# A change to a kernel

A Trainium2 kernel in Tile for eight cores. Each change is traced through the code before it is run; then its result is given, and at the end why.

## The inputs

From the reference program:

~~~python
kernel_name = 'mk_audio_tower_d1_tok_audfeat2048_r4_d5baf7'
~~~

The reference program's inputs, by name, type and shape, before any split over the cores:

~~~text
x: bfloat16 [8, 750, 320]
L0_tok_ln_pre_g: bfloat16 [640]
L0_tok_ln_pre_b: bfloat16 [640]
L0_tok_router_w: bfloat16 [8, 640]
L0_tok_router_b: bfloat16 [8]
L0_tok_shared_w12: bfloat16 [256, 640]
L0_tok_shared_w3: bfloat16 [512, 128]
L0_tok_experts_w12: bfloat16 [8, 256, 640]
L0_tok_experts_w3: bfloat16 [8, 512, 128]
L0_tok_ln_post_g: bfloat16 [512]
L0_tok_ln_post_b: bfloat16 [512]
L0_attn_Wq: bfloat16 [2048, 512]
L0_attn_bq: bfloat16 [2048]
L0_attn_Wk: bfloat16 [512, 512]
L0_attn_bk: bfloat16 [512]
L0_attn_Wv: bfloat16 [512, 512]
L0_attn_bv: bfloat16 [512]
L0_attn_Wo: bfloat16 [512, 2048]
L0_ffn_gate_w: bfloat16 [8, 512]
L0_ffn_w_gate: bfloat16 [8, 512, 352]
L0_ffn_w_up: bfloat16 [8, 512, 352]
L0_ffn_w_down: bfloat16 [8, 352, 512]
L0_ffn_shgate_w: bfloat16 [512]
L0_ffn_shw_gate: bfloat16 [512, 704]
L0_ffn_shw_up: bfloat16 [512, 704]
L0_ffn_shw_down: bfloat16 [704, 512]
~~~

## The kernel

This version passes the check below. Parts that the changes do not touch are left out, as marked.

~~~python
from concourse import libnrt, mybir
import concourse.bass as bass
from concourse.masks import make_identity
BF = mybir.dt.bfloat16
F32 = mybir.dt.float32
F16 = mybir.dt.float16
ACT = mybir.ActivationFunctionType
ALU = mybir.AluOpType
AX = mybir.AxisListType
T = 375
NT = [128, 128, 119]
E = 8
HF = 352
HS = 704
CAP = 128
REG = 384
NS = E * REG
EP = 5
PC = E - EP
ND = EP * REG
def input_shard_spec():
    return {"x": (("core_a", "core_b", "hbm"), None, None)}
def kernel(tc, ins, outs):
# ... lines 24 to 26 left out
    with tc.sbuf_pool(name="w", bufs=1) as wp, tc.sbuf_pool(name="c", bufs=1) as cp, \
            tc.sbuf_pool(name="s", bufs=2) as sp, tc.psum_pool(name="ps", bufs=1) as psp, \
            tc.tile_pool(name="dram", bufs=1, space=bass.MemoryType.DRAM) as dp:
        def bank(tag, bufs, shape, dt):
            t = psp.tile([128, 512 if dt == F32 else 1024], dt, name=tag, tag=tag, bufs=bufs)
            f = 1
            for v in shape[1:]:
                f *= v
            t = t[0:shape[0], 0:f]
            return t.rearrange("p (a b) -> p a b", a=shape[1]) if len(shape) == 3 else t
        def mm(shape, dt=F32):
            return bank("mm", 4, shape, dt)
        def acct(shape, dt=F32):
            return bank("acc", 3, shape, dt)
        def sm(shape, dt=F32):
            return bank("sm", 1, shape, dt)
        aw = tc.alloc_tile_pool(name="aw", bufs=1)
        tp = tc.alloc_tile_pool(name="tok", bufs=1)
        def after(inst, dep):
            tc.add_manual_dep(inst.ins, dep.ins.name, mybir.DependencyInfo(mybir.DependencyClass.Sync, mybir.DependencyReason.DATA),
                              reason="order")
        def order(inst, dep):
            tc.add_manual_dep(inst.ins, dep.ins.name, mybir.DependencyInfo(mybir.DependencyClass.NoSync, mybir.DependencyReason.SCHED_ONLY),
                              reason="order")
        pid = nc.partition_id()
        idb = cp.tile([128, 128], BF, name="idb")
        make_identity(nc, idb[:])
        idh = cp.tile([128, 128], F16, name="idh")
        make_identity(nc, idh[:])
        mhalf = cp.tile([128, 1], F32, name="mhalf")
        nc.vector.memset(mhalf[:], -0.5)
        ones = cp.tile([128, 128], BF, name="ones")
        nc.vector.memset(ones[:], 1.0)
        dum = cp.tile([128, 1], F32, name="dum")
        nc.scalar.activation(out=dum[:], in_=mhalf[:], func=ACT.Silu)
        pwm = bank("sm", 1, [128, 512], F32)
        def warm_up(c, w, dep=None):
            for v in range(c):
                m_ = (nc.tensor.matmul(pwm[:, 0:w * 128], lhsT=ones[:], rhs=ones[:].unsqueeze(1).to_broadcast([128, w, 128]), start=True, stop=True))
                if dep is not None and v == 0:
                    after(m_, dep)
        warm_up(12, 4)
        xt = tp.tile([128, 3, 640], BF, name="xt")
# ... lines 70 to 74 left out
        rows = cp.tile([10, 128], BF, name="rows")
        rowb = cp.tile([16, 128], BF, name="rowb")
        rw = cp.tile([8, 640], BF, name="rw")
        rb_bc = cp.tile([128, 8], BF, name="rb_bc")
        gw = cp.tile([9, 512], BF, name="gw")
        pg = cp.tile([128, 512], BF, name="pg")
        pb = cp.tile([128, 512], BF, name="pb")
        bk = cp.tile([128, 512], BF, name="bk")
        bvb = cp.tile([128, 512], BF, name="bvb")
# ... lines 84 to 86 left out
        w12T = tp.tile([128, 5, 9 * 256], BF, name="w12T")
        w3T = tp.tile([128, 1, 9 * 512], BF, name="w3T")
        wkT = aw.tile([128, 4, 512], BF, name="wkT")
        wvT = aw.tile([128, 4, 512], BF, name="wvT")
        wqT = aw.tile([128, 4, 2048], BF, name="wqT")
        woT = aw.tile([128, 16, 512], BF, name="woT")
        wgf = wp.tile([128, 4 * E * HF + 32], BF, name="wg")
        wuf = wp.tile([128, 4 * E * HF + 32], BF, name="wu")
        nc.vector.memset(wgf[:, 4 * E * HF:], 0.0)
        nc.vector.memset(wuf[:, 4 * E * HF:], 0.0)
        wg = wgf[:, 0:4 * E * HF].rearrange("p (k e h) -> p k e h", k=4, e=E)
        wu = wuf[:, 0:4 * E * HF].rearrange("p (k e h) -> p k e h", k=4, e=E)
        swg = wp.tile([128, 4, 768], BF, name="swg")
        swu = wp.tile([128, 4, 640], BF, name="swu")
        swd = wp.tile([128, 6, 512], BF, name="swd")
        nc.sync.dma_start_transpose(out=w12T[:, :, 2048:2304], in_=ins["L0_tok_shared_w12"][:, :])
        xT = tp.tile([128, 5, 384], BF, name="xT", tag="xa")
# ... lines 104 to 127 left out
        def load_gu(v):
            k = v // 2
            wt, nm = ((wg, "L0_ffn_w_gate"), (wu, "L0_ffn_w_up"))[v % 2]
            return nc.sync.dma_start(out=wt[:, k, :, :], in_=ins[nm][:, k * 128:(k + 1) * 128, :].rearrange("e p h -> p e h"))
        last_stat = [None, None]
        def stats(src_chunks, n, eps, dep=None):
            st = sp.tile([128, len(src_chunks), 6], F32, name="st", bufs=3)
            for c, a in enumerate(src_chunks):
                bs = nc.vector.bn_stats(out=st[:n, c, :], in_=a)
                if dep is not None:
                    after(bs, dep)
            mv = sp.tile([128, 2], F32, name="mv", bufs=3)
            nc.vector.bn_aggr(out=mv[:n, :], in_=st[:n])
            rs = sp.tile([128, 1], F32, name="rs", bufs=3)
            last_stat[0] = nc.vector.tensor_scalar_add(rs[:n], mv[:n, 1:2], eps)
            last_stat[1] = nc.gpsimd.tensor_tensor(out=rs[:n], in0=rs[:n], in1=mhalf[:n], op=ALU.pow)
            return mv, rs
        def normalize(dst, src, mv, rs, n):
            return nc.vector.tensor_scalar(out=dst, in0=src, scalar1=mv[:n, 0:1], scalar2=rs[:n, 0:1],
                                           op0=ALU.subtract, op1=ALU.mult)
        def normalize_act(dst, src, mv, rs, n):
            nm = sp.tile([128, 1], F32, name="nm", bufs=3)
            nc.gpsimd.tensor_scalar(out=nm[:n], in0=mv[:n, 0:1], scalar1=rs[:n, 0:1], scalar2=-1.0, op0=ALU.mult, op1=ALU.mult)
            nc.scalar.activation(out=dst, in_=src, func=ACT.Identity, scale=rs[:n, 0:1], bias=nm[:n, 0:1])
        colv = cp.tile([128, 10], F32, name="colv")
        bq1 = cp.tile([128, 16], F32, name="bq1")
        nbq = cp.tile([128, 16], F32, name="nbq")
        bqc = cp.tile([128, 16], F32, name="bqc")
        rwT = cp.tile([128, 5, 8], BF, name="rwT")
        gwT = cp.tile([128, 4, 9], BF, name="gwT")
        nxT = tp.tile([128, 5, 384], F16, name="nxT")
        n16 = cp.tile([128, 3, 640], F16, name="n16", tag="hn")
        combT = cp.tile([16, 384], F16, name="combT")
        ln = cp.tile([128, 3, 512], F16, name="ln")
        sel = cp.tile([16, 8, 128], BF, name="sel")
        c1 = cp.tile([128, 8], F32, name="c1")
        c0 = cp.tile([128, 8], F32, name="c0")
        prs = cp.tile([128, 4, 32], F32, name="prs")
        mvs, rss = [], []
        def pre_ln(i, dep=None):
            mv, rs = stats([xt[:, i, 0:320], xt[:, i, 320:640]], 128, 1e-6, dep)
            mvs.append(mv)
            rss.append(rs)
            return normalize(n16[:, i, :], xt[:, i, :], mv, rs, 128)
        pre_ln(0)
        norm1 = pre_ln(1)
        tri = cp.tile([128, 128], BF, name="tri")
        nc.gpsimd.affine_select(out=tri[:], in_=ones[:], compare_op=ALU.is_gt, fill=0.0, base=0,
                                pattern=[[1, 128]], channel_multiplier=-1)
        iota8 = cp.tile([128, 8], F32, name="iota8")
        nc.gpsimd.iota(iota8[:], pattern=[[1, 8]], base=0, channel_multiplier=0, allow_small_or_imprecise_dtypes=True)
        xg = dp.tile([NS, 512], F16, name="xg")
        yd = dp.tile([ND, 512], BF, name="yd")
        p = mm([128, 10], BF)
        nc.tensor.transpose(p[:], rows[:], idb[0:10, 0:10])
        nc.scalar.copy(colv[:], p[:])
        p = mm([128, 5, 8], BF)
        for k in range(5):
            nc.tensor.transpose(p[:, k, :], rw[:, k * 128:(k + 1) * 128], idb[0:8, 0:8])
        nc.scalar.copy(rwT[:], p[:])
        rgb = cp.tile([128, 2, 5, 8], F32, name="rgb")
        rg = cp.tile([128, 5, 32], BF, name="rg")
        for v in range(2):
            nc.gpsimd.tensor_tensor(out=rgb[:, v], in0=rwT[:], in1=colv[:, v * 5:v * 5 + 5].unsqueeze(2).to_broadcast([128, 5, 8]), op=ALU.mult)
            nc.gpsimd.tensor_copy(rg[:, :, v * 16:v * 16 + 8], rgb[:, v])
            last_rg = nc.gpsimd.tensor_tensor(out=rg[:, :, v * 16 + 8:v * 16 + 16], in0=rgb[:, v], in1=rg[:, :, v * 16:v * 16 + 8], op=ALU.subtract)
        id2 = cp.tile([16, 8], BF, name="id2")
        after(nc.gpsimd.tensor_tensor(out=id2[:], in0=idb[0:16, 0:8], in1=idb[0:16, 8:16], op=ALU.add), last_rg)
        nc.gpsimd.tensor_copy(sel[:], id2[:].unsqueeze(2).to_broadcast([16, 8, 128]))
        def pre_T(k, i0, i1):
            p = (acct if k < 3 else mm)([128, (i1 - i0) * 128], F16)
            for i in range(i0, i1):
                nc.tensor.transpose(p[:, (i - i0) * 128:(i - i0 + 1) * 128], n16[:, i, k * 128:(k + 1) * 128], idh[:])
            dst = nxT[:, k, i0 * 128:i1 * 128]
            if k % 2 == 1:
                return nc.scalar.activation(out=dst, in_=p[:], func=ACT.Identity, scale=colv[:, k:k + 1], bias=colv[:, 5 + k:6 + k])
            else:
                return nc.vector.tensor_scalar(out=dst, in0=p[:], scalar1=colv[:, k:k + 1], scalar2=colv[:, 5 + k:6 + k],
                                        op0=ALU.mult, op1=ALU.add)
# ... lines 207 to 209 left out
        actT = tp.tile([128, 9, 384], F16, name="actT", tag="xa")
        eorder = [8] + list(range(8))
        gmm = [None]
        def tok_gu(es, t0, w):
# ... lines 214 to 221 left out
            s = sp.tile([128, 512], F32, name="st_", bufs=2)
# ... lines 223 to 242 left out
        lg = cp.tile([128, 3, 8], F32, name="lg")
        mx = cp.tile([128, 3, 8], F32, name="mx")
        ex = cp.tile([128, 3, 8], F32, name="ex")
        mk = cp.tile([128, 3, 8], F32, name="mk")
        z = cp.tile([128, 3], F32, name="z")
        d = cp.tile([128, 3], F32, name="d")
        comb = cp.tile([128, 3, 16], F16, name="comb")
# ... lines 250 to 261 left out
        et = cp.tile([128, 3, 8], F32, name="et")
# ... lines 263 to 283 left out
        tiles = list(range(3))
        lT = cp.tile([128, 4, 384], F16, name="lT")
        sk = cp.tile([128, 3, 512], BF, name="sk")
        va = cp.tile([128, 3, 4, 130], BF, name="va")
        nc.gpsimd.memset(va[:, :, :, 128:130], 1.0)
        h = cp.tile([128, 3, 512], F32, name="h", tag="hn")
# ... lines 290 to 308 left out
        def kv_T(i):
            p = mm([128, 4, 128], F16)
            for k in range(4):
                nc.tensor.transpose(p[:, k, :], ln[:, i, k * 128:(k + 1) * 128], idh[:])
            nc.scalar.copy(lT[:, :, i * 128:(i + 1) * 128], p[:])
        def kv_stage(i):
# ... lines 315 to 322 left out
            ek = sp.tile([128, 512], BF, name="ek")
            kp = pk
            if i == 2:
                kp = sp.tile([128, 512], F32, name="kp")
# ... lines 327 to 342 left out
        after(nc.scalar.activation(out=dum[:], in_=dum[:], func=ACT.Exp), lsilu)
# ... lines 344 to 356 left out
        wdp = tc.alloc_tile_pool(name="wdp", bufs=1)
        tp2 = tc.alloc_tile_pool(name="att", bufs=1)
        wd = wdp.tile([128, E, 3, 512], BF, name="wd")
        attT = tp2.tile([128, 16, 384], F16, name="attT")
        sqT = tp2.tile([128, 8, 384], BF, name="sqT")
        kv = cp.tile([128, 4, 130], BF, name="kv")
        nc.gpsimd.memset(sqT[:, :, T:384], 1.0)
        def kv_group(g):
            pkv = acct([128, 2, 130])
            for v in range(2):
                for i in range(3):
                    n = NT[i]
                    nc.tensor.matmul(pkv[:, v, :], lhsT=sk[:n, i, (g + v) * 128:(g + v + 1) * 128], rhs=va[:n, i, g + v, :], start=i == 0, stop=i == 2)
            if g == 0:
                nc.vector.tensor_copy(kv[:, 0:2, :], pkv[:])
            else:
                nc.scalar.copy(kv[:, 2:4, :], pkv[:])
        def q_mm(pq, hh, t0, t1):
            for k in range(4):
                nc.tensor.matmul(pq[:, t0:t1], lhsT=wqT[:, k, hh * 128:(hh + 1) * 128], rhs=lT[:, k, t0:t1], start=k == 0, stop=k == 3)
        def q_head(hh):
            if hh in early:
                pq = early[hh]
                q_mm(pq, hh, 256, T)
            else:
                pq = mm([128, 384])
                q_mm(pq, hh, 0, T)
            eq = sp.tile([128, 384], BF, name="eq", bufs=3)
            if hh == 1:
                nc.vector.tensor_scalar(out=eq[:, 0:T], in0=pq[:, 0:T], scalar1=bqc[:, hh:hh + 1], scalar2=0.0, op0=ALU.add, op1=ALU.min)
                nc.scalar.activation(out=eq[:, 0:T], in_=eq[:, 0:T], func=ACT.Exp)
            else:
                nc.scalar.activation(out=eq[:, 0:T], in_=pq[:, 0:T], func=ACT.Relu, scale=-1.0, bias=nbq[:, hh:hh + 1])
                nc.scalar.activation(out=eq[:, 0:T], in_=eq[:, 0:T], func=ACT.Exp, scale=-1.0)
            return nc.vector.scalar_tensor_tensor(out=sqT[:, hh % 8, 0:T], in0=pq[:, 0:T], scalar=bq1[:, hh:hh + 1], in1=eq[:, 0:T], op0=ALU.add, op1=ALU.max)
        rns = {}
        def att_group(g, i):
            n = 128
            if i == 0:
                pn = sm([128, 3, 4])
                for ii in range(3):
                    for j in range(4):
                        hh = g * 4 + j
                        nc.tensor.matmul(pn[:, ii, j:j + 1], lhsT=sqT[:, hh % 8, ii * 128:(ii + 1) * 128], rhs=kv[:, g, 128:129], start=True, stop=True)
                rn = sp.tile([128, 3, 4], F32, name="rn", bufs=2)
                nc.vector.tensor_scalar_add(rn[:], pn[:], 1e-6)
                nc.vector.reciprocal(rn[:], rn[:])
                rns[g] = rn
            rn = rns[g][:, i, :]
            po = acct([128, 4, 128])
            for j in range(4):
                hh = g * 4 + j
                nc.tensor.matmul(po[:n, j, :], lhsT=sqT[:, hh % 8, i * 128:i * 128 + n], rhs=kv[:, g, 0:128], start=True, stop=True)
            at = tp2.tile([128, 512], F16, name="at", bufs=5)
            nc.vector.tensor_mul(at[:n, :].rearrange("p (j e) -> p j e", j=4), po[:n],
                                 rn.unsqueeze(2).to_broadcast([n, 4, 128]))
            if g < 3:
                nc.sync.dma_start_transpose(out=attT[:, g * 4:(g + 1) * 4, i * 128:(i + 1) * 128], in_=at[:])
            return at
        def att_T(i, at):
            p = mm([128, 4, 128], F16)
            for j in range(4):
                nc.tensor.transpose(p[:, j, :], at[:, j * 128:(j + 1) * 128], idh[:])
            nc.scalar.copy(attT[:, 12:16, i * 128:(i + 1) * 128], p[:])
# ... lines 421 to 425 left out
        for hh in range(3):
            early[hh] = acct([128, 384])
            q_mm(early[hh], hh, 0, 256)
        kv_T(2)
        kv_stage(2)
        for g in range(4):
            lq = q_head(g * 4)
            if g < 2:
                after(load_gu(g + 2), lq)
            if g == 1:
                zt = sp.tile([128, 512], F16, name="zt", tag="l2lo", bufs=3)
                nc.gpsimd.memset(zt[:], 0.0)
                after(nc.sync.dma_start(out=xg[:].rearrange("(s p) d -> p s d", p=REG)[0:128], in_=zt[:].unsqueeze(1).to_broadcast([128, 8, 512])), lq)
            q_head(g * 4 + 1)
            if g == 0:
                kv_group(0)
                kv_group(2)
            else:
                att_group(g - 1, 0)
            q_head(g * 4 + 2)
# ... lines 446 to 450 left out
        dum2 = cp.tile([128, 1], F32, name="dum2")
        after(nc.scalar.activation(out=dum2[:], in_=mhalf[:], func=ACT.Silu), last_q)
        for v in (4, 5, 6, 7):
            after(load_gu(v), last_q)
        for j in range(2):
            after(nc.sync.dma_start(out=wd[:, :, j, :], in_=ins["L0_ffn_w_down"][:, j * 128:(j + 1) * 128, :].rearrange("e p h -> p e h")), last_q)
        after(nc.sync.dma_start(out=wd[0:96, :, 2, :], in_=ins["L0_ffn_w_down"][:, 256:352, :].rearrange("e p h -> p e h")), last_q)
        h2 = h
        l2 = ln
        l2T = lT
        hm = cp.tile([128, 3, 8], F32, name="hm")
        scat = []
        base8 = cp.tile([1, 8], BF, name="base8")
        nc.gpsimd.tensor_scalar_mul(base8[:], iota8[0:1, :], float(REG))
        ok2 = cp.tile([128, 3, 2], F32, name="ok2")
        wk = cp.tile([128, 3, 2], F32, name="wk")
        slotg = cp.tile([128, 3, 2], mybir.dt.uint32, name="slotg")
        hi8 = cp.tile([128, 3, 8], mybir.dt.uint32, name="hi8")
        oh = cp.tile([128, 3, 2, 8], F32, name="oh")
        msk = cp.tile([128, 3, 8], BF, name="msk")
        th = cp.tile([128, 3], F32, name="th")
        tw = cp.tile([128, 3, 2], F32, name="tw")
        wts = cp.tile([128, 3, 3], F32, name="wts")
        op = cp.tile([128, 3, 2, 8], F32, name="op")
        ef = cp.tile([128, 3, 2], F32, name="ef")
        pos = cp.tile([128, 3, 2], F32, name="pos")
        slc = cp.tile([128, 3, 2], F32, name="slc")
        sl2 = cp.tile([128, 3, 2], F32, name="sl2")
        slot = cp.tile([128, 3, 2], mybir.dt.uint32, name="slot")
        def wo_part(pw, i, h0, h1):
            n = 128
            for hh in range(h0, h1):
                nc.tensor.matmul(pw[:n], lhsT=attT[:, hh, i * 128:i * 128 + n], rhs=woT[:, hh, :], start=hh == 0, stop=hh == 15)
        def wo_post(pw, i):
            n = 128
            nc.vector.tensor_add(h2[:n, i, :], pw[:n], h[:n, i, :])
            mv, rs = stats([h2[:n, i, :]], n, 1e-5)
            normalize(l2[:n, i, :], h2[:n, i, :], mv, rs, n)
            l2n = sp.tile([128, 512], F32, name="kp")
            normalize_act(l2n[:n, :], h2[:n, i, :], mv, rs, n)
            l2lo = sp.tile([128, 512], F16, name="l2lo", tag="l2lo", bufs=3)
            (nc.vector if i == 2 else nc.gpsimd).tensor_sub(l2lo[:n, :], l2n[:n, :], l2[:n, i, :])
            return l2lo
        def l2_stage(i, l2lo):
# ... lines 495 to 502 left out
            loT = sp.tile([128, 4, 128], F16, name="loT", bufs=2)
# ... lines 504 to 520 left out
            nc.vector.tensor_tensor(out=op[:, i], in0=oh[:, i], in1=pp[:].unsqueeze(1).to_broadcast([128, 2, 8]), op=ALU.mult)
            with nc.allow_low_precision(reason="one small integer and zeros"):
                ls = nc.vector.tensor_reduce(out=slot[:, i, :], in_=op[:, i], axis=AX.X, op=ALU.add)
            for k in range(2):
                scat.append(nc.gpsimd.indirect_dma_start(
                    out=xg[:], out_offset=bass.IndirectOffsetOnAxis(ap=slot[:n, i, k:k + 1], axis=0),
                    in_=l2[:n, i, :], in_offset=None, bounds_check=NS - 1, oob_is_err=False))
            return ls
        def weights(ls):
            order(nc.vector.tensor_sub(th[:], hm[:, :, 0], hm[:, :, 1]), ls)
            nc.scalar.activation(out=tw[:, :, 0], in_=th[:], func=ACT.Tanh, scale=0.5)
            order(nc.gpsimd.tensor_copy(sl2[:], slot[:]), scat[5])
            nc.gpsimd.tensor_scalar(out=wts[:, :, 0], in0=tw[:, :, 0], scalar1=0.5, scalar2=0.5, op0=ALU.mult, op1=ALU.add)
            nc.gpsimd.tensor_scalar(out=wts[:, :, 1], in0=tw[:, :, 0], scalar1=-0.5, scalar2=0.5, op0=ALU.mult, op1=ALU.add)
            order(nc.gpsimd.tensor_scalar(out=wts[:, :, 2], in0=tw[:, :, 1], scalar1=0.5, scalar2=0.5, op0=ALU.mult, op1=ALU.add), scat[5])
            nc.gpsimd.tensor_scalar(out=slc[:], in0=sl2[:], scalar1=float(-ND), scalar2=None, op0=ALU.add)
            order(nc.gpsimd.tensor_copy(ef[:], hi8[:, :, 0:2]), scat[5])
            nc.gpsimd.tensor_scalar(out=pos[:], in0=ef[:], scalar1=float(-REG), scalar2=None, op0=ALU.mult)
            nc.gpsimd.tensor_add(pos[:], pos[:], sl2[:])
            nc.gpsimd.tensor_scalar(out=ok2[:], in0=pos[:], scalar1=float(CAP), scalar2=None, op0=ALU.is_lt)
            nc.gpsimd.tensor_scalar(out=ef[:], in0=ef[:], scalar1=float(EP), scalar2=None, op0=ALU.is_lt)
            nc.gpsimd.tensor_mul(ok2[:], ok2[:], ef[:])
            nc.gpsimd.tensor_mul(wk[:], wts[:, :, 0:2], ok2[:])
            nc.gpsimd.tensor_mul(ef[:], sl2[:], ok2[:])
            nc.gpsimd.tensor_copy(slotg[:], ef[:])
        def combine_matrix(i):
            sc = f2.tile([128, PC * 128], F16, name="sc", bufs=3)
            s2 = f2.tile([128, PC * 128], F16, name="sc2", bufs=1)
            for k, t in enumerate((sc, s2)):
                order(nc.vector.tensor_scalar(out=t[:], in0=iota2[:], scalar1=slc[:, i, k:k + 1], scalar2=wts[:, i, k:k + 1],
                                              op0=ALU.is_equal, op1=ALU.mult), last_sh)
            nc.vector.tensor_add(sc[:], sc[:], s2[:])
            return sc
        pw = [mm([128, 512]) for i in range(3)]
        wo_part(pw[0], 0, 0, 8)
        ats = [att_group(3, i) for i in range(3)]
# ... lines 557 to 567 left out
        wo_part(pw[2], 2, 12, 16)
        with tc.high_priority():
            lo2 = wo_post(pw[2], 2)
        tp2.release()
        f2 = tc.alloc_tile_pool(name="ffn", bufs=1)
        shT = f2.tile([128, 3072], BF, name="shT", tag="shy")[:, 0:2304].rearrange("p (j t) -> p j t", j=6)
        xgT = f2.tile([128, 4, E * CAP], F16, name="xgT")
        def shared_gu(j, t0, t1):
            w = t1 - t0
            bk_ = acct if t0 == 0 and j % 2 == 1 else mm
            g = bk_([128, w])
            for k in range(4):
                nc.tensor.matmul(g[:], lhsT=swg[:, k, j * 128:(j + 1) * 128], rhs=l2T[:, k, t0:t1], start=k == 0, stop=k == 3)
            s = sp.tile([128, 384], BF, name="s", bufs=3)
            if j == 5:
                nc.scalar.activation(out=s[64:128, 0:w], in_=g[0:64], func=ACT.Silu)
                return nc.vector.tensor_mul(shT[64:128, j, t0:t1], s[64:128, 0:w], g[64:128])
            u = bk_([128, w])
            for k in range(4):
                nc.tensor.matmul(u[:], lhsT=swu[:, k, j * 128:(j + 1) * 128], rhs=l2T[:, k, t0:t1], start=k == 0, stop=k == 3)
            nc.scalar.activation(out=s[:, 0:w], in_=g[:], func=ACT.Silu)
            return nc.vector.tensor_mul(shT[:, j, t0:t1], s[:, 0:w], u[:])
# ... lines 590 to 594 left out
        for j in range(6):
            if j == 1:
                with tc.high_priority():
                    ls = l2_stage(2, lo2)
                weights(ls)
            shared_gu(j, 128, 256)
        for j in range(6):
            last_sh = shared_gu(j, 256, T)
        pt = sm([128, 8])
        for j in range(3):
            nc.tensor.matmul(pt[:], lhsT=ones[:NT[j], :], rhs=msk[:NT[j], j, :], start=j == 0, stop=j == 2)
        cnt = cp.tile([128, 1], F32, name="cnt")
        cnti = cp.tile([128, 1], mybir.dt.int32, name="cnti")
        nc.vector.tensor_reduce(out=cnt[:], in_=pt[:], axis=AX.X, op=ALU.max)
        nc.vector.tensor_copy(cnti[:], cnt[:])
        def shared_down(i, j0, j1, acc=None):
            if acc is None:
                acc = acct([128, 512])
            for j in range(j0, j1):
                q = 64 if j == 5 else 0
                nc.tensor.matmul(acc[:], lhsT=shT[q:, j, i * 128:(i + 1) * 128], rhs=swd[q:, j, :], start=j == 0, stop=j == 5)
            if j1 == 6:
                nc.vector.scalar_tensor_tensor(out=h2[:, i, :], in0=acc[:], scalar=wts[:, i, 2:3], in1=h2[:, i, :], op0=ALU.mult, op1=ALU.add)
            return acc
        for a_ in range(6):
            for b_ in range(a_):
                tc.declare_no_dep(scat[a_].ins, scat[b_].ins, reason="every token has a slot of its own")
        for e in range(E):
            ld = nc.sync.dma_start_transpose(out=xgT[:, :, e * CAP:(e + 1) * CAP], in_=xg[e * REG:e * REG + CAP, :])
            for a_ in range(6):
                tc.add_manual_dep(ld.ins, scat[a_].ins.name, mybir.DependencyInfo(mybir.DependencyClass.Sync, mybir.DependencyReason.DATA), reason="gathered rows")
        for i in range(3):
            shared_down(i, 0, 6)
        def expert_gu(e):
            g = mm([128, 384])
            u = mm([128, 384])
            for (dst, wf) in ((g, wgf), (u, wuf)):
                for j in range(3):
                    for k in range(4):
                        c = (k * E + e) * HF + j * 128
                        nc.tensor.matmul(dst[:, j * 128:(j + 1) * 128], lhsT=wf[:, c:c + 128], rhs=xgT[:, k, e * CAP:(e + 1) * CAP],
                                         start=k == 0, stop=k == 3)
            s = sp.tile([128, 384], BF, name="s", bufs=3)
            nc.scalar.activation(out=s[:], in_=g[:], func=ACT.Silu)
            a = sp.tile([128, 384], BF, name="a", bufs=3)
            nc.vector.tensor_mul(a[:], s[:], u[:])
            return a
        def expert_down(e, a):
            y = acct([128, 512]) if e < EP else mm([128, 512])
            for j in range(3):
                m = min(128, HF - j * 128)
                nc.tensor.matmul(y[:], lhsT=a[:m, j * 128:(j + 1) * 128], rhs=wd[:m, e, j, :], start=j == 0, stop=j == 2)
            ys = sp.tile([128, 512], BF, name="ys", bufs=3)
            if e % 2 == 0 or e == E - 1:
                nc.scalar.copy(ys[:], y[:])
            else:
                nc.vector.tensor_copy(ys[:], y[:])
            if e < EP:
                nc.sync.dma_start(out=yd[e * REG:e * REG + CAP, :], in_=ys[:])
            return ys
        iota2 = f2.tile([128, PC * 128], F16, name="iota2")
        nc.gpsimd.iota(iota2[:].rearrange("p (v c) -> p v c", v=PC), pattern=[[REG, PC], [1, 128]], base=0, channel_multiplier=0, allow_small_or_imprecise_dtypes=True)
        cT = f2.tile([128, PC, 384], F16, name="cT")
        yg = f2.tile([128, 3072], BF, name="yg", tag="shy").rearrange("p (j d) -> p j d", j=6)
        def gather_rows():
            for i in range(3):
                n = NT[i]
                for k in range(2):
                    nc.gpsimd.indirect_dma_start(
                        out=yg[:n, i * 2 + k, :], out_offset=None, in_=yd[:],
                        in_offset=bass.IndirectOffsetOnAxis(ap=slotg[:n, i, k:k + 1], axis=0), bounds_check=ND - 1, oob_is_err=False)
        def add_rows(i):
            n = NT[i]
            for k in range(2):
                a_ = nc.vector.scalar_tensor_tensor(out=h2[:n, i, :], in0=yg[:n, i * 2 + k, :], scalar=wk[:n, i, k:k + 1], in1=h2[:n, i, :],
                                                    op0=ALU.mult, op1=ALU.add)
                if i > 0 and k == 0:
                    after(a_, done[i - 1])
        prev = None
        yss = {}
        for e in range(E):
            a = expert_gu(e)
            if prev is not None:
                yss[e - 1] = expert_down(e - 1, prev)
                if e == EP:
                    gather_rows()
            prev = a
            if e == 2:
                scs = [combine_matrix(i) for i in range(3)]
            if e == 4:
                for v in range(PC):
                    p = mm([128, 384], F16)
                    for i in range(3):
                        nc.tensor.transpose(p[:, i * 128:(i + 1) * 128], scs[i][:, v * 128:(v + 1) * 128], idh[:])
                    nc.vector.tensor_copy(cT[:, v, :], p[:])
        acc = [acct([128, 512]) for i in range(3)]
        for v in range(PC - 1):
            for i in range(3):
                nc.tensor.matmul(acc[i][:], lhsT=cT[:, v, i * 128:(i + 1) * 128], rhs=yss[EP + v][:], start=v == 0, stop=False)
        yss[E - 1] = expert_down(E - 1, prev)
        mine = sk
        done = []
        for i in range(3):
            last_c = nc.tensor.matmul(acc[i][:], lhsT=cT[:, PC - 1, i * 128:(i + 1) * 128], rhs=yss[E - 1][:], start=False, stop=True)
        over = nc.values_load(cnti[0:1, 0:1], min_val=0, max_val=T)
        with tc.If(over > CAP):
            fc = sp.tile([128, 3, 8], F16, name="fc", bufs=1)
            fw = sp.tile([128, 2], F32, name="fw")
            fo = sp.tile([128, 2, 8], F32, name="fo")
            nc.vector.memset(fc[96:128, 2, :], 0.0)
            for i in range(3):
                n = NT[i]
                nc.vector.tensor_scalar(out=fw[:n], in0=pos[:n, i, :], scalar1=float(CAP), scalar2=None, op0=ALU.is_ge)
                nc.vector.tensor_mul(fw[:n], fw[:n], wts[:n, i, 0:2])
                nc.vector.tensor_tensor(out=fo[:n], in0=oh[:n, i], in1=fw[:n].unsqueeze(2).to_broadcast([n, 2, 8]), op=ALU.mult)
                nc.vector.tensor_add(fc[:n, i, :], fo[:n, 0, :], fo[:n, 1, :])
            pc = sm([8, 384], F16)
            for i in range(3):
                order(nc.tensor.transpose(pc[:, i * 128:(i + 1) * 128], fc[:, i, :], idh[:]), last_c)
            nc.vector.tensor_copy(combT[0:8, :], pc[:])
            for e in range(E):
                fa = []
                for j in range(3):
# ... lines 718 to 725 left out
                    if j == 0:
                        cb = sm([128, T])
                        nc.tensor.matmul(cb[:], lhsT=sel[0:8, e, :], rhs=combT[0:8, 0:T], start=True, stop=True)
                        cbs = sp.tile([128, 384], BF, name="cbs", tag="eq", bufs=3)[:, 0:T]
                        nc.scalar.copy(cbs[:], cb[:])
                    s = sp.tile([128, 384], BF, name="s", bufs=3)
                    nc.scalar.activation(out=s[:m, 0:T], in_=g[:m], func=ACT.Silu)
                    a = sp.tile([128, 384], BF, name="a", bufs=3)
                    nc.vector.tensor_mul(a[:m, 0:T], s[:m, 0:T], u[:m])
                    nc.vector.tensor_mul(a[:m, 0:T], a[:m, 0:T], cbs[:m])
                    fa.append(a)
                for i in range(3):
                    n = NT[i]
                    y = mm([128, 512])
                    for j in range(3):
                        m = min(128, HF - j * 128)
                        nc.tensor.matmul(y[:n, :], lhsT=fa[j][:m, i * 128:i * 128 + n], rhs=wd[:m, e, j, :], start=j == 0, stop=j == 2)
                    nc.vector.tensor_add(h2[:n, i, :], y[:n, :], h2[:n, i, :])
        for i in range(3):
            add_rows(i)
            done.append(nc.vector.tensor_add(mine[:, i, :], acc[i][:], h2[:, i, :]))
        f2.release()
        wdp.release()
        aw.release()
        f3 = tc.alloc_tile_pool(name="fin", bufs=1)
        every = [f3.tile([128, 8, 512], BF, name=f"every{i}") for i in range(3)]
        inv = {libnrt.physical_to_logical_core_id(p, 0): p for p in range(128)}
        every_aps = [t[:] for t in every]
        for i in range(3):
            n = NT[i]
            nc.scalar.dma_start(out=out[0, i * 128:i * 128 + n, :], in_=mine[:n, i, :])
        with tc.collective(replica_groups=[list(range(8))], shared_outs=every_aps, sems=3) as cc:
            for arm in tc.SwitchCoreId([mybir.EngineType.Pool], n=128):
                r = arm.logical % 8
                root = inv[arm.logical - r]
                to = libnrt.PhysicalAddress.from_phys(root)
                for i in range(3):
                    if r > 0:
                        cc.remote_dma(every[i][:, r, :], mine[:, i, :], remote_sem=cc.sems[i], pid=to.pnc, routing_id=to.rid,
                                      dma_engine_mask=libnrt.get_dma_mask_from_physical(arm.pa.phys, root))
                if r == 0:
                    cc.wait_entry_barrier(synchronizes=every_aps)
                    for i in range(3):
                        inc = sum(bin(libnrt.get_dma_mask_from_physical(inv[arm.logical + v], root)).count("1") for v in range(1, 8))
                        cc.wait_inc(cc.sems[i], inc, acquire=[every[i][:]])
        with tc.If(pid == 0):
            for i in range(3):
                n = NT[i]
                nc.sync.dma_start(out=out[1:8, i * 128:i * 128 + n, :].rearrange("b t d -> t b d"), in_=every[i][:n, 1:8, :])
        f3.release()
~~~

## The check

Each version is built for the chip and then run in the instruction-level simulator with its race detector on. The run must end, and the outputs must be finite and agree with the reference within bounds. A version can fail by a data race, a semaphore race, a deadlock, NaN or inf, wrong values, a read of memory that it has not written, or a refusal by the build. The simulator fills memory that was never written with NaN and refuses most reads of bytes that still belong to an earlier tile. Tile gives a tile its slot at its first write; tiles of one tag take their slots in the order in which the code first writes them, while other ready work may be reordered; a deadlock over slots is found when the kernel is built.

## Change 1, to the kernel above

~~~diff
--- before.py
+++ after.py
@@ -15,7 +15,7 @@
 CAP = 128
 REG = 384
 NS = E * REG
-EP = 5
+EP = 3
 PC = E - EP
 ND = EP * REG
 def input_shard_spec():
@@ -86,10 +86,10 @@
         nc.scalar.dma_start(out=rw[:], in_=ins["L0_tok_router_w"][:, :])
         w12T = tp.tile([128, 5, 9 * 256], BF, name="w12T")
         w3T = tp.tile([128, 1, 9 * 512], BF, name="w3T")
-        wkT = aw.tile([128, 4, 512], BF, name="wkT")
-        wvT = aw.tile([128, 4, 512], BF, name="wvT")
-        wqT = aw.tile([128, 4, 2048], BF, name="wqT")
-        woT = aw.tile([128, 16, 512], BF, name="woT")
+        wkT = aw.tile([128, 4, 512], BF, name="wkT", tag="wkT")
+        wvT = aw.tile([128, 4, 512], BF, name="wvT", tag="wvT")
+        wqT = aw.tile([128, 4, 2048], BF, name="wqT", tag="wqT")
+        woT = aw.tile([128, 16, 512], BF, name="woT", tag="woT")
         wgf = wp.tile([128, 4 * E * HF + 32], BF, name="wg")
         wuf = wp.tile([128, 4 * E * HF + 32], BF, name="wu")
         nc.vector.memset(wgf[:, 4 * E * HF:], 0.0)
@@ -178,6 +178,7 @@
         nc.gpsimd.iota(iota8[:], pattern=[[1, 8]], base=0, channel_multiplier=0, allow_small_or_imprecise_dtypes=True)
         xg = dp.tile([NS, 512], F16, name="xg")
         yd = dp.tile([ND, 512], BF, name="yd")
+        wt = dp.tile([NS, 2], F32, name="wt")
         p = mm([128, 10], BF)
         nc.tensor.transpose(p[:], rows[:], idb[0:10, 0:10])
         nc.scalar.copy(colv[:], p[:])
@@ -436,6 +437,7 @@
                 zt = sp.tile([128, 512], F16, name="zt", tag="l2lo", bufs=3)
                 nc.gpsimd.memset(zt[:], 0.0)
                 after(nc.sync.dma_start(out=xg[:].rearrange("(s p) d -> p s d", p=REG)[0:128], in_=zt[:].unsqueeze(1).to_broadcast([128, 8, 512])), lq)
+                after(nc.sync.dma_start(out=wt[:].flatten().rearrange("(p f) -> p f", p=128), in_=zt[:, 0:NS * 4 // 128].bitcast(F32)), lq)
             q_head(g * 4 + 1)
             if g == 0:
                 kv_group(0)
@@ -460,6 +462,7 @@
         l2T = lT
         hm = cp.tile([128, 3, 8], F32, name="hm")
         scat = []
+        wsc = []
         base8 = cp.tile([1, 8], BF, name="base8")
         nc.gpsimd.tensor_scalar_mul(base8[:], iota8[0:1, :], float(REG))
         ok2 = cp.tile([128, 3, 2], F32, name="ok2")
@@ -474,7 +477,8 @@
         op = cp.tile([128, 3, 2, 8], F32, name="op")
         ef = cp.tile([128, 3, 2], F32, name="ef")
         pos = cp.tile([128, 3, 2], F32, name="pos")
-        slc = cp.tile([128, 3, 2], F32, name="slc")
+        wtk = cp.tile([128, 3, 2, 2], F32, name="wtk")
+        nc.gpsimd.iota(wtk[:, :, :, 1], pattern=[[128, 3], [0, 2]], base=0, channel_multiplier=1, allow_small_or_imprecise_dtypes=True)
         sl2 = cp.tile([128, 3, 2], F32, name="sl2")
         slot = cp.tile([128, 3, 2], mybir.dt.uint32, name="slot")
         def wo_part(pw, i, h0, h1):
@@ -533,7 +537,7 @@
             nc.gpsimd.tensor_scalar(out=wts[:, :, 0], in0=tw[:, :, 0], scalar1=0.5, scalar2=0.5, op0=ALU.mult, op1=ALU.add)
             nc.gpsimd.tensor_scalar(out=wts[:, :, 1], in0=tw[:, :, 0], scalar1=-0.5, scalar2=0.5, op0=ALU.mult, op1=ALU.add)
             order(nc.gpsimd.tensor_scalar(out=wts[:, :, 2], in0=tw[:, :, 1], scalar1=0.5, scalar2=0.5, op0=ALU.mult, op1=ALU.add), scat[5])
-            nc.gpsimd.tensor_scalar(out=slc[:], in0=sl2[:], scalar1=float(-ND), scalar2=None, op0=ALU.add)
+            nc.gpsimd.tensor_copy(wtk[:, :, :, 0], wts[:, :, 0:2])
             order(nc.gpsimd.tensor_copy(ef[:], hi8[:, :, 0:2]), scat[5])
             nc.gpsimd.tensor_scalar(out=pos[:], in0=ef[:], scalar1=float(-REG), scalar2=None, op0=ALU.mult)
             nc.gpsimd.tensor_add(pos[:], pos[:], sl2[:])
@@ -543,14 +547,11 @@
             nc.gpsimd.tensor_mul(wk[:], wts[:, :, 0:2], ok2[:])
             nc.gpsimd.tensor_mul(ef[:], sl2[:], ok2[:])
             nc.gpsimd.tensor_copy(slotg[:], ef[:])
-        def combine_matrix(i):
-            sc = f2.tile([128, PC * 128], F16, name="sc", bufs=3)
-            s2 = f2.tile([128, PC * 128], F16, name="sc2", bufs=1)
-            for k, t in enumerate((sc, s2)):
-                order(nc.vector.tensor_scalar(out=t[:], in0=iota2[:], scalar1=slc[:, i, k:k + 1], scalar2=wts[:, i, k:k + 1],
-                                              op0=ALU.is_equal, op1=ALU.mult), last_sh)
-            nc.vector.tensor_add(sc[:], sc[:], s2[:])
-            return sc
+            for i in range(3):
+                for k in range(2):
+                    wsc.append(nc.gpsimd.indirect_dma_start(
+                        out=wt[:], out_offset=bass.IndirectOffsetOnAxis(ap=slot[:NT[i], i, k:k + 1], axis=0),
+                        in_=wtk[:NT[i], i, k, :], in_offset=None, bounds_check=NS - 1, oob_is_err=False))
         pw = [mm([128, 512]) for i in range(3)]
         wo_part(pw[0], 0, 0, 8)
         ats = [att_group(3, i) for i in range(3)]
@@ -570,7 +571,7 @@
             lo2 = wo_post(pw[2], 2)
         tp2.release()
         f2 = tc.alloc_tile_pool(name="ffn", bufs=1)
-        shT = f2.tile([128, 3072], BF, name="shT", tag="shy")[:, 0:2304].rearrange("p (j t) -> p j t", j=6)
+        shT = f2.tile([128, 6, 384], BF, name="shT")
         xgT = f2.tile([128, 4, E * CAP], F16, name="xgT")
         def shared_gu(j, t0, t1):
             w = t1 - t0
@@ -607,95 +608,24 @@
         cnti = cp.tile([128, 1], mybir.dt.int32, name="cnti")
         nc.vector.tensor_reduce(out=cnt[:], in_=pt[:], axis=AX.X, op=ALU.max)
         nc.vector.tensor_copy(cnti[:], cnt[:])
-        def shared_down(i, j0, j1, acc=None):
-            if acc is None:
-                acc = acct([128, 512])
-            for j in range(j0, j1):
+        HV = (slice(0, 256), slice(256, 512))
+        def shared_down(i, v):
+            acc = (acct if v == 0 else mm)([128, 256])
+            for j in range(6):
                 q = 64 if j == 5 else 0
-                nc.tensor.matmul(acc[:], lhsT=shT[q:, j, i * 128:(i + 1) * 128], rhs=swd[q:, j, :], start=j == 0, stop=j == 5)
-            if j1 == 6:
-                nc.vector.scalar_tensor_tensor(out=h2[:, i, :], in0=acc[:], scalar=wts[:, i, 2:3], in1=h2[:, i, :], op0=ALU.mult, op1=ALU.add)
-            return acc
+                lm = nc.tensor.matmul(acc[:], lhsT=shT[q:, j, i * 128:(i + 1) * 128], rhs=swd[q:, j, HV[v]], start=j == 0, stop=j == 5)
+            nc.vector.scalar_tensor_tensor(out=h2[:, i, HV[v]], in0=acc[:], scalar=wts[:, i, 2:3], in1=h2[:, i, HV[v]], op0=ALU.mult, op1=ALU.add)
+            return lm
         for a_ in range(6):
             for b_ in range(a_):
                 tc.declare_no_dep(scat[a_].ins, scat[b_].ins, reason="every token has a slot of its own")
+                tc.declare_no_dep(wsc[a_].ins, wsc[b_].ins, reason="every token has a slot of its own")
         for e in range(E):
             ld = nc.sync.dma_start_transpose(out=xgT[:, :, e * CAP:(e + 1) * CAP], in_=xg[e * REG:e * REG + CAP, :])
             for a_ in range(6):
                 tc.add_manual_dep(ld.ins, scat[a_].ins.name, mybir.DependencyInfo(mybir.DependencyClass.Sync, mybir.DependencyReason.DATA), reason="gathered rows")
         for i in range(3):
-            shared_down(i, 0, 6)
-        def expert_gu(e):
-            g = mm([128, 384])
-            u = mm([128, 384])
-            for (dst, wf) in ((g, wgf), (u, wuf)):
-                for j in range(3):
-                    for k in range(4):
-                        c = (k * E + e) * HF + j * 128
-                        nc.tensor.matmul(dst[:, j * 128:(j + 1) * 128], lhsT=wf[:, c:c + 128], rhs=xgT[:, k, e * CAP:(e + 1) * CAP],
-                                         start=k == 0, stop=k == 3)
-            s = sp.tile([128, 384], BF, name="s", bufs=3)
-            nc.scalar.activation(out=s[:], in_=g[:], func=ACT.Silu)
-            a = sp.tile([128, 384], BF, name="a", bufs=3)
-            nc.vector.tensor_mul(a[:], s[:], u[:])
-            return a
-        def expert_down(e, a):
-            y = acct([128, 512]) if e < EP else mm([128, 512])
-            for j in range(3):
-                m = min(128, HF - j * 128)
-                nc.tensor.matmul(y[:], lhsT=a[:m, j * 128:(j + 1) * 128], rhs=wd[:m, e, j, :], start=j == 0, stop=j == 2)
-            ys = sp.tile([128, 512], BF, name="ys", bufs=3)
-            if e % 2 == 0 or e == E - 1:
-                nc.scalar.copy(ys[:], y[:])
-            else:
-                nc.vector.tensor_copy(ys[:], y[:])
-            if e < EP:
-                nc.sync.dma_start(out=yd[e * REG:e * REG + CAP, :], in_=ys[:])
-            return ys
-        iota2 = f2.tile([128, PC * 128], F16, name="iota2")
-        nc.gpsimd.iota(iota2[:].rearrange("p (v c) -> p v c", v=PC), pattern=[[REG, PC], [1, 128]], base=0, channel_multiplier=0, allow_small_or_imprecise_dtypes=True)
-        cT = f2.tile([128, PC, 384], F16, name="cT")
-        yg = f2.tile([128, 3072], BF, name="yg", tag="shy").rearrange("p (j d) -> p j d", j=6)
-        def gather_rows():
-            for i in range(3):
-                n = NT[i]
-                for k in range(2):
-                    nc.gpsimd.indirect_dma_start(
-                        out=yg[:n, i * 2 + k, :], out_offset=None, in_=yd[:],
-                        in_offset=bass.IndirectOffsetOnAxis(ap=slotg[:n, i, k:k + 1], axis=0), bounds_check=ND - 1, oob_is_err=False)
-        def add_rows(i):
-            n = NT[i]
-            for k in range(2):
-                a_ = nc.vector.scalar_tensor_tensor(out=h2[:n, i, :], in0=yg[:n, i * 2 + k, :], scalar=wk[:n, i, k:k + 1], in1=h2[:n, i, :],
-                                                    op0=ALU.mult, op1=ALU.add)
-                if i > 0 and k == 0:
-                    after(a_, done[i - 1])
-        prev = None
-        yss = {}
-        for e in range(E):
-            a = expert_gu(e)
-            if prev is not None:
-                yss[e - 1] = expert_down(e - 1, prev)
-                if e == EP:
-                    gather_rows()
-            prev = a
-            if e == 2:
-                scs = [combine_matrix(i) for i in range(3)]
-            if e == 4:
-                for v in range(PC):
-                    p = mm([128, 384], F16)
-                    for i in range(3):
-                        nc.tensor.transpose(p[:, i * 128:(i + 1) * 128], scs[i][:, v * 128:(v + 1) * 128], idh[:])
-                    nc.vector.tensor_copy(cT[:, v, :], p[:])
-        acc = [acct([128, 512]) for i in range(3)]
-        for v in range(PC - 1):
-            for i in range(3):
-                nc.tensor.matmul(acc[i][:], lhsT=cT[:, v, i * 128:(i + 1) * 128], rhs=yss[EP + v][:], start=v == 0, stop=False)
-        yss[E - 1] = expert_down(E - 1, prev)
-        mine = sk
-        done = []
-        for i in range(3):
-            last_c = nc.tensor.matmul(acc[i][:], lhsT=cT[:, PC - 1, i * 128:(i + 1) * 128], rhs=yss[E - 1][:], start=False, stop=True)
+            last_c = shared_down(i, 0)
         over = nc.values_load(cnti[0:1, 0:1], min_val=0, max_val=T)
         with tc.If(over > CAP):
             fc = sp.tile([128, 3, 8], F16, name="fc", bufs=1)
@@ -741,35 +671,118 @@
                         m = min(128, HF - j * 128)
                         nc.tensor.matmul(y[:n, :], lhsT=fa[j][:m, i * 128:i * 128 + n], rhs=wd[:m, e, j, :], start=j == 0, stop=j == 2)
                     nc.vector.tensor_add(h2[:n, i, :], y[:n, :], h2[:n, i, :])
+        ax = aw.tile([128, 4, 512], BF, name="ax", tag="wvT").rearrange("p a b -> p (a b)")[:, 0:PC * 384].rearrange("p (a b) -> p a b", a=PC)
+        ev = [aw.tile([128, 4, 8, 256], BF, name=f"every{v}", tag=t) for v, t in enumerate(("wqT", "woT"))]
+        def expert_gu(e):
+            g = mm([128, 384])
+            u = mm([128, 384])
+            for (dst, wf) in ((g, wgf), (u, wuf)):
+                for j in range(3):
+                    for k in range(4):
+                        c = (k * E + e) * HF + j * 128
+                        nc.tensor.matmul(dst[:, j * 128:(j + 1) * 128], lhsT=wf[:, c:c + 128], rhs=xgT[:, k, e * CAP:(e + 1) * CAP],
+                                         start=k == 0, stop=k == 3)
+            s = sp.tile([128, 384], BF, name="s", bufs=3)
+            nc.scalar.activation(out=s[:], in_=g[:], func=ACT.Silu)
+            a = sp.tile([128, 384], BF, name="a", bufs=3) if e < EP else ax[:, e - EP, :]
+            nc.vector.tensor_mul(a[:], s[:], u[:])
+            return a
+        def expert_down(e, a, v=None):
+            w = 512 if v is None else 256
+            y = (mm if v == 1 else acct)([128, w])
+            for j in range(3):
+                m = min(128, HF - j * 128)
+                nc.tensor.matmul(y[:], lhsT=a[:m, j * 128:(j + 1) * 128], rhs=wd[:m, e, j, :] if v is None else wd[:m, e, j, HV[v]], start=j == 0, stop=j == 2)
+            ys = f2.tile([128, 512], BF, name="ys", bufs=2) if v is None else f2.tile([128, 256], BF, name="yh", bufs=2 * PC)
+            if e % 2 == 0 or e == E - 1:
+                nc.scalar.copy(ys[:], y[:])
+            else:
+                nc.vector.tensor_copy(ys[:], y[:])
+            if v is None:
+                nc.sync.dma_start(out=yd[e * REG:e * REG + CAP, :], in_=ys[:])
+            else:
+                yss[e, v] = ys
+        iotat = f2.tile([128, 384], F16, name="iotat")
+        nc.gpsimd.iota(iotat[:], pattern=[[1, 384]], base=0, channel_multiplier=0, allow_small_or_imprecise_dtypes=True)
+        cT = aw.tile([128, 4, 512], F16, name="cT", tag="wkT").rearrange("p a b -> p (a b)")[:, 0:PC * 384].rearrange("p (a b) -> p a b", a=PC)
+        wsl = f2.tile([128, PC, 2], F32, name="wsl")
+        nc.sync.dma_start(out=wsl[:], in_=wt[:].rearrange("(e s) c -> s e c", s=REG)[0:CAP, EP:E, :])
+        yg = [ev[c // 4][:, 3].rearrange("p (a b) d -> p a (b d)", b=2)[:, c % 4] for c in (0, 1, 2, 4, 5, 6)]
+        def gather_rows():
+            for i in range(3):
+                n = NT[i]
+                for k in range(2):
+                    nc.gpsimd.indirect_dma_start(
+                        out=yg[i * 2 + k][:n], out_offset=None, in_=yd[:],
+                        in_offset=bass.IndirectOffsetOnAxis(ap=slotg[:n, i, k:k + 1], axis=0), bounds_check=ND - 1, oob_is_err=False)
+        def add_rows(i):
+            n = NT[i]
+            for k in range(2):
+                nc.vector.scalar_tensor_tensor(out=h2[:n, i, :], in0=yg[i * 2 + k][:n], scalar=wk[:n, i, k:k + 1], in1=h2[:n, i, :],
+                                               op0=ALU.mult, op1=ALU.add)
+        def comb(acc, i, e, v):
+            nc.tensor.matmul(acc[:], lhsT=cT[:, e - EP, i * 128:(i + 1) * 128], rhs=yss[e, v][:], start=e == EP, stop=e == E - 1)
+        mine = sk
+        def finish(acc, i, v):
+            nc.vector.tensor_add(mine[:, i, HV[v]], acc[:], h2[:, i, HV[v]])
+        yss = {}
+        am = {}
+        for e in range(E):
+            am[e] = expert_gu(e)
+            if e > 0:
+                expert_down(e - 1, am[e - 1], 0 if e > EP else None)
+                if e == EP:
+                    gather_rows()
+            if e == EP:
+                for v in range(PC):
+                    nc.vector.tensor_scalar(out=cT[:, v, :], in0=iotat[:], scalar1=wsl[:, v, 1:2], scalar2=wsl[:, v, 0:1],
+                                            op0=ALU.is_equal, op1=ALU.mult)
+        acc = [acct([128, 256]) for i in range(3)]
         for i in range(3):
             add_rows(i)
-            done.append(nc.vector.tensor_add(mine[:, i, :], acc[i][:], h2[:, i, :]))
-        f2.release()
-        wdp.release()
-        aw.release()
-        f3 = tc.alloc_tile_pool(name="fin", bufs=1)
-        every = [f3.tile([128, 8, 512], BF, name=f"every{i}") for i in range(3)]
+        for e in range(EP, E - 2):
+            for i in range(3):
+                comb(acc[i], i, e, 0)
+        expert_down(E - 1, am[E - 1], 0)
+        for i in range(3):
+            comb(acc[i], i, E - 2, 0)
+        for i in range(3):
+            comb(acc[i], i, E - 1, 0)
+            finish(acc[i], i, 0)
+        for i in range(2):
+            shared_down(i, 1)
+        for e in range(EP, E):
+            expert_down(e, am[e], 1)
+        shared_down(2, 1)
+        for i in range(3):
+            acc[i] = acct([128, 256])
+            for e in range(EP, E):
+                comb(acc[i], i, e, 1)
+            finish(acc[i], i, 1)
+        pieces = [(i, v) for v in range(2) for i in range(3)]
+        every = [ev[v][:, i] for i, v in pieces]
         inv = {libnrt.physical_to_logical_core_id(p, 0): p for p in range(128)}
-        every_aps = [t[:] for t in every]
-        for i in range(3):
+        for i, v in pieces:
             n = NT[i]
-            nc.scalar.dma_start(out=out[0, i * 128:i * 128 + n, :], in_=mine[:n, i, :])
-        with tc.collective(replica_groups=[list(range(8))], shared_outs=every_aps, sems=3) as cc:
+            nc.scalar.dma_start(out=out[0, i * 128:i * 128 + n, HV[v]], in_=mine[:n, i, HV[v]])
+        with tc.collective(replica_groups=[list(range(8))], shared_outs=every, sems=6) as cc:
             for arm in tc.SwitchCoreId([mybir.EngineType.Pool], n=128):
                 r = arm.logical % 8
                 root = inv[arm.logical - r]
                 to = libnrt.PhysicalAddress.from_phys(root)
-                for i in range(3):
+                for c, (i, v) in enumerate(pieces):
                     if r > 0:
-                        cc.remote_dma(every[i][:, r, :], mine[:, i, :], remote_sem=cc.sems[i], pid=to.pnc, routing_id=to.rid,
+                        cc.remote_dma(every[c][:, r, :], mine[:, i, HV[v]], remote_sem=cc.sems[c], pid=to.pnc, routing_id=to.rid,
                                       dma_engine_mask=libnrt.get_dma_mask_from_physical(arm.pa.phys, root))
                 if r == 0:
-                    cc.wait_entry_barrier(synchronizes=every_aps)
-                    for i in range(3):
+                    cc.wait_entry_barrier(synchronizes=every)
+                    for c in range(6):
                         inc = sum(bin(libnrt.get_dma_mask_from_physical(inv[arm.logical + v], root)).count("1") for v in range(1, 8))
-                        cc.wait_inc(cc.sems[i], inc, acquire=[every[i][:]])
+                        cc.wait_inc(cc.sems[c], inc, acquire=[every[c]])
         with tc.If(pid == 0):
-            for i in range(3):
+            for c, (i, v) in enumerate(pieces):
                 n = NT[i]
-                nc.sync.dma_start(out=out[1:8, i * 128:i * 128 + n, :].rearrange("b t d -> t b d"), in_=every[i][:n, 1:8, :])
-        f3.release()
+                nc.sync.dma_start(out=out[1:8, i * 128:i * 128 + n, HV[v]].rearrange("b t d -> t b d"), in_=every[c][:n, 1:8, :])
+        f2.release()
+        wdp.release()
+        aw.release()
~~~

### Trace

1. Hunks in order.
 - `EP` 5 to 3: `PC` becomes 5, `ND` 1152, `NS` stays 3072.
 - Tags `wkT`, `wvT`, `wqT`, `woT` are named in `aw` (bufs=1).
 - New DRAM tile `wt` [3072, 2] F32, zeroed from `zt` on the sync queue.
 - `slc` is replaced by `wtk` [128, 3, 2, 2], and six indirect scatters `wsc` write `wt`.
 - `combine_matrix` goes; `shT` becomes a plain [128, 6, 384].
 - `shared_down` is cut into column halves: `acct` for half 0, `mm` for half 1.
 - The expert block moves after the `If`; `ax`, `ev`, `cT` reuse tags of `aw`; `expert_down` takes a half `v`; `cT` is built from `wsl`; `yg` lies in `ev[..][:, 3]`.
 - The collective sends six pieces with six semaphores, and `f3` goes.

2. Zeroing of `wt`: 3072 × 2 = 6144 floats, 48 per partition. The source is `zt[:, 0:NS*4//128]`, 96 F16 elements, 192 bytes, 48 floats. The sizes agree, and `zt` is memset before.

3. Are the combine weights right? `wtk[..., 1]` is an iota with 128·i + p, the token id; `wtk[..., 0]` copies `wts[:, :, 0:2]` after both columns are written. `wsl` reads rows 0 to 127 of experts 3 to 7. An empty slot holds weight 0 and id 0, so its row of `cT` is all zeros. A token past `CAP` lands in rows 128 to 383 of its expert, which `wsl` does not read. Columns 375 to 383 match no id. The values hold up.

4. Is the `wsl` load ordered after all six `wsc`? The six scatters have the whole `wt[:]` as destination, and `tc.declare_no_dep(wsc[a_].ins, wsc[b_].ins, ...)` cuts the order among them. For `xg` the same cut is followed by six explicit `add_manual_dep` calls on each load; for `wsl` there is none. Whether the tracker keeps an edge to each earlier whole-tile writer, or only to the last, cannot be read from these lines. The Trainium skill's DMA page says that two DMAs through one engine are not ordered in completion. This remains a possible race.

5. Reused `aw` slots: `wqT` is 4·2048·2 = 16384 bytes; an `ev` tile is 4·8·256·2 = 16384. `woT` is 16·512·2 = 16384 as well. `ax` and `cT` are 4096 bytes each, like `wvT` and `wkT`, and use PC·384 = 1920 of 2048 elements. All fit. The first writes into them come after the attention and output projection reads in code, so Tile orders them by release.

6. `yg`: c runs over 0, 1, 2, 4, 5, 6. `ev[c // 4][:, 3]` viewed as [128, 4, 512] gives three distinct blocks from each `ev` tile. The pieces sent use `[:, 0]` to `[:, 2]`, disjoint from block 3. Rejected tokens have `slotg` 0, a row that expert 0 writes, and `wk` 0. Rows past `n` are not read by `add_rows`.

7. PSUM slots: tag `mm` has 4, `acc` 3, `sm` 1. The tag choice in `expert_down` is now `y = (mm if v == 1 else acct)([128, w])`. The old line was `acct([128, 512]) if e < EP else mm([128, 512])`, so a late expert formerly went to `mm`. With v None or 0 the tile is now of tag `acc`.

8. First trips. `shared_down(0..2, 0)`: three `acc` tiles, each freed by its `scalar_tensor_tensor`. Loop e = 1: expert 0 takes an `acc` slot, freed by the copy to `ys`. Middle trip e = 4: `expert_down(3, am[3], 0)` takes one, freed by the copy to `yh`. Last trip e = 7: `expert_down(6, am[6], 0)`, freed likewise. Nothing blocks up to here.

9. After the loop, `acc = [acct([128, 256]) for i in range(3)]`. The first writes are `comb(acc[i], i, 3, 0)` for i = 0, 1, 2, so these three tiles take all three `acc` slots. Trips e = 4 and 5 only accumulate.

10. Next in code: `expert_down(E - 1, am[E - 1], 0)`. Here v is 0, so y is a fourth live tile of tag `acc`. Can one of the three be freed first? Each is last read by `finish(acc[i], i, 0)`, which reads the sum after `comb(acc[i], i, E - 1, 0)`. That matmul has `rhs=yss[7, 0][:]`, the `yh` tile filled by copying y from this very `expert_down`. So y waits for a slot, the slot waits for `finish`, `finish` waits for `comb` of expert 7, and `comb` waits for y. The cycle is closed.

11. Could the scheduler write y before the `acc[i]`? Tiles of one tag are first written in code order, and the `comb` loop over e = 3, 4 stands before this call, so y comes after all three on every schedule. Could the count of slots be larger? `bank("acc", 3, shape, dt)` fixes 3, and `bank` always makes a full-bank tile, so the 256-column shape does not let two tiles share one slot. The suspicion stands.

12. Remaining places. The second half calls `expert_down(e, am[e], 1)` and `shared_down(i, 1)` in `mm`, one tile at a time, each freed by its reader; `acc[i]` is then reallocated and finished one after another. `yh` has 2·PC = 10 buffers for ten tiles. `ys` has two, freed by the `yd` stores. `f2` drops `sc`, `sc2`, `iota2`, its own `cT` and the larger `shT`, and gains `ys`, `yh`, `iotat`, `wsl`: growth of a few hundred bytes, while `ys` leaves `sp`. New operands: `tensor_scalar` with two F32 [128, 1] scalars from SBUF, and `iota` and `tensor_copy` on Pool in SBUF; none touches PSUM from Pool.

13. The collective: six pieces, `sems=6`, `wait_inc(cc.sems[c], inc, ...)` with one transfer per sender and piece. Semaphores and pieces match in number.

14. Weighing: the possible race on `wt` needs a particular tracker behaviour and would show only in a run. The cycle over the three `acc` slots is certain on every schedule and is found while the slots are assigned, before any run. The forecast is a deadlock over PSUM slots at `expert_down(E - 1, am[E - 1], 0)`.

Verdict before the run: it deadlocks (chance of passing: 3 in 100).

### Result

The version deadlocked.

~~~text
concourse.bass_interp.DeadlockException: Deadlock detected!
Tile acc_2592 (needed by I-2593, InstMatmult from kernel.py::695) is waiting for a slot of tag 'acc' (without tag= or offset=, a tile's tag is its name) of pool 'ps' (bufs=3); all of that tag's slots are held by acc_2574, acc_2575, acc_2576.
Tile mm_2647 (needed by I-2648, InstMatmult from kernel.py::695) is waiting for a slot of tag 'mm' (without tag= or offset=, a tile's tag is its name) of pool 'ps' (bufs=4); all of that tag's slots are held by mm_2623, mm_2629, mm_2635, mm_2641.
If the tiles on a line above must be live at the same time, raise bufs= for their tag or give some of them another tag.
Core 0, ins I-2594, InstMatmult from kernel.py::695 deadlocked waiting for instruction I-2593, InstMatmult from kernel.py::695 to start in instruction I-2594
Core 0, ins I-2595, InstMatmult from kernel.py::695 deadlocked waiting for instruction I-2594, InstMatmult from kernel.py::695 to start in instruction I-2595
Core 0, ins I-2597, InstTensorCopy from kernel.py::698 deadlocked waiting for instruction I-2595, InstMatmult from kernel.py::695 to complete in instruction I-2597
Core 0, ins I-2601, InstMatmult from kernel.py::724 deadlocked waiting for instruction I-2597, InstTensorCopy from kernel.py::698 to complete in instruction I-2601
Core 0, ins I-2602, InstTensorTensor from kernel.py::727 deadlocked waiting for instruction I-2601, InstMatmult from kernel.py::724 to complete in instruction I-2602
Core 0, ins I-2603, InstMatmult from kernel.py::724 deadlocked waiting for instruction I-2597, InstTensorCopy from kernel.py::698 to complete in instruction I-2603
Core 0, ins I-2604, InstTensorTensor from kernel.py::727 deadlocked waiting for instruction I-2603, InstMatmult from kernel.py::724 to complete in instruction I-2604
Core 0, ins I-2628, InstTensorCopy from kernel.py::700 deadlocked waiting for in
~~~

## Trying a fix

Step 10 found this fault: `acc_2592` at line 695 is the `y` of `expert_down(E - 1, am[E - 1], 0)`, and `acc_2574` to `acc_2576` are the three sums. The `mm_2647` line belongs to the second-half experts queued behind it. Expert 7 needs the `mm` tag.

~~~diff
--- before.py
+++ after.py
@@ -690,5 +690,5 @@
         def expert_down(e, a, v=None):
             w = 512 if v is None else 256
-            y = (mm if v == 1 else acct)([128, w])
+            y = (mm if v == 1 or e == E - 1 else acct)([128, w])
             for j in range(3):
                 m = min(128, HF - j * 128)
~~~

Expert 7 now fills an `mm` slot, emptied by its copy to `yh`, so the matmuls of `comb` and then `finish` can run and free the three `acc` slots. No `mm` tile is held across that call: `g` and `u` of expert 7 are read before it. No space is added. The risk left is step 4: the load of `wsl` has no explicit dependency on each of the six `wsc` scatters, which the deadlock may have hidden. Chance of passing: 66 in 100.

The patched version passed the check.

The run confirms that a slot of another tag for expert 7's `y` ends the deadlock, and it reports no race on `wt`, the risk that the forecast named; the patched version was not run on a chip. The patch cures the fault for the check and gives up no part of the change. Calling `expert_down(E - 1, am[E - 1], 0)` before the first `comb` would be another way: its `y` would then take an `acc` slot that its copy to `yh` frees without needing any of the sums.

## Why change 1 failed

The rule that decides the case comes from the code's slot counts and the stated order of first writes within a tag: a tile that an open sum still needs cannot wait for that sum's slot. More slots would not fit, since 4 + 3 + 1 tiles of one bank fill the 8 banks of PSUM. Before the change, `acct([128, 512]) if e < EP else mm([128, 512])` put the last expert in `mm`, although it was written after the three sums there too.

On a chip. The build stops while the instructions are being ordered, so no program exists and nothing reaches a chip.

The trace in hindsight. Steps 9 and 10 decided it, and step 11 ruled out escape by write order or by sharing a slot. Step 11 has a false count: it gives the `comb` loop before the call as e = 3, 4, but `range(EP, E - 2)` is 3, 4 and 5, as step 9 has it; its conclusion stands. Step 12's figures hold when recounted: `yh` needs 2 · 5 = 10 tiles and has 10, and `f2` without `xgT` goes from 12288 to 12584 bytes before padding. That step looked at `mm` only with half 1 running normally; the message shows four tiles held in the stuck state.

Step 4 left open whether the `wsl` load is ordered after all six `wsc`; it rested on unknown tracker behaviour. The patched version keeps those lines, and its check reported no race.

To carry over. When a change moves a PSUM tile to another tag, count the accumulators of that tag still open at its first write. If they fill the tag's slots, check whether closing every one of them needs the value that this tile produces.
